# A change to a kernel

A Trainium2 kernel in raw Bass. Each change is traced through the code before it is run; then its result is given, and at the end why.

## The inputs

The reference program's inputs, by name, type and shape:

~~~text
x: float32 [8, 256, 128]
ctx_1024: float32 [8, 512, 128]
mask_SxS2_bk1: bool [256, 512]
L0_attn_Wq: float32 [128, 128]
L0_attn_bq: float32 [128]
L0_attn_Wk: float32 [128, 128]
L0_attn_bk: float32 [128]
L0_attn_Wv: float32 [128, 128]
L0_attn_bv: float32 [128]
L0_attn_Wo: float32 [128, 128]
L0_attn_bo: float32 [128]
L0_xattn_q_w: float32 [128, 128]
L0_xattn_q_b: float32 [128]
L0_xattn_k_w: float32 [128, 128]
L0_xattn_k_b: float32 [128]
L0_xattn_v_w: float32 [128, 128]
L0_xattn_v_b: float32 [128]
L0_xattn_o_w: float32 [128, 128]
L0_xattn_o_b: float32 [128]
L0_ffn_Wg: float32 [128, 8]
L0_ffn_bg: float32 [8]
L0_ffn_We: float32 [8, 128, 128]
L0_ffn_be: float32 [8, 128]
L1_attn_w_in: float32 [384, 128]
L1_attn_b_in: float32 [384]
L1_attn_w_out: float32 [128, 128]
L1_attn_b_out: float32 [128]
L1_xattn_Wq: float32 [128, 128]
L1_xattn_Wk: float32 [128, 128]
L1_xattn_Wv: float32 [128, 128]
L1_xattn_Wo: float32 [128, 128]
L1_xattn_lambda_param: float32 []
L1_xattn_ln1_g: float32 [128]
L1_xattn_ln1_b: float32 [128]
L1_xattn_ln2_g: float32 [128]
L1_xattn_ln2_b: float32 [128]
L1_xattn_ffn_w1: float32 [128, 512]
L1_xattn_ffn_b1: float32 [512]
L1_xattn_ffn_w2: float32 [512, 128]
L1_xattn_ffn_b2: float32 [128]
L1_ffn_w_up: float32 [512, 128]
L1_ffn_w_down: float32 [128, 512]
~~~

## The kernel

This version passes the check below. Parts that the changes do not touch are left out, as marked.

~~~python
from contextlib import ExitStack
import numpy as np
import concourse.bass as bass
from concourse import mybir
F32 = mybir.dt.float32
BF16 = mybir.dt.bfloat16
U8 = mybir.dt.uint8
ALU = mybir.AluOpType
ACT = mybir.ActivationFunctionType
AX = mybir.AxisListType
P = 128
B, S, D, SK = 8, 256, 128, 512
TQ, TK = S // P, SK // P
NE, FF = 8, 512
FC = FF // P
PARTS = 3
Q_OF = (0, 1, 2, 0, 1, 0)
K_OF = (0, 1, 0, 2, 0, 1)
NPROD = len(Q_OF)
NEG_MAX = -1.0e30
NEG_EXP = -3.0e38
LN_EPS, DEN_EPS, RMS_EPS = 1e-5, 1e-6, 1e-8
VW = 32
HEADS = (16, 16, 16, 8)
HD = tuple(D // h for h in HEADS)
KEYS = (S, SK, S, SK)
GROUPS = tuple(h // 4 for h in HEADS)
SCALE = (1.0, 8 ** -0.5, 8 ** -0.5, 16 ** -0.5)
MAX_UNITS = (0, 8, 4, 8)
KEEP_AFTER = (0, 4, 2, 4)
EXP_UNITS = (2, 8, 4, 8)
PHASES = range(4)
MAX_ROWS = 4 * PARTS
CUT = 2
FIRST_STEPS = (((("load", 0), ("load", 1), ("to0", 0), ("pause", 8), ("core", 0, 0, (0, 4)), ("to1", 0)),),)
STEPS = (
    ((("pause", 8), ("core", 1, 0, (0, CUT))), (("to0", 1),)),
    ((("core", 0, 1, (0, 4)),),),
    ((("core", 1, 0, (CUT, 4)),), (("to1", 1),)),
    ((("core", 1, 1, (0, 4)),), (("to2", 0),)),
    ((("core", 2, 0, (0, 4)),), (("to2", 1),)),
    ((("pause", 8), ("core", 2, 1, (0, 4))), (("to3", 0),)),
    ((("core", 3, 0, (0, 2)),), (("next load", 0), ("to3", 1))),
    ((("core", 3, 1, (0, 2)),), (("next load", 1), ("end", 0))),
    ((("next to0", 0), ("pause", 8), ("next core", 0, 0, (0, 4)), ("next to1", 0)), (("end", 1),)),
)
TICKS = {"load": 1, "to0": 17, "to1": 21, "to2": 42, "to3": 21, "end": 36}
CHAIN_TIME = {"load": 0.1, "to0": 14, "to1": 22, "to2": 45, "to3": 20, "end": 48}
CORE_TIME = (13, 60, 28, 35)
CORE_LATE = 2
W_COLS = {}
_at = 0
for _n, _w in (("q0", D), ("k0", D), ("v0", D), ("o0", D), ("q1", D), ("k1", D), ("v1", D), ("o1", D),
               ("gate", NE), ("experts", NE * D), ("q2", D), ("k2", D), ("v2", D), ("o2", D),
               ("q3", D), ("k3", D), ("v3", D), ("o3", D), ("ffn1", FF), ("ffn2", FF),
               ("up", FF), ("down", FF)):
    W_COLS[_n] = (_at, _at + _w)
    _at += _w
W_TOTAL = _at
W_LOADS = (0, W_COLS["q1"][0], W_COLS["q2"][0], W_COLS["up"][0], W_TOTAL)
C_COLS = {n: i for i, n in enumerate(("q0", "k0", "q1", "k1", "q2", "k2", "zero", "ffn1"))}
C_TOTAL = C_COLS["ffn1"] + FC
R_COLS = {}
_at = 0
for _n, _w in (("v0", D), ("o0", D), ("v1", D), ("o1", D), ("v2", D), ("o2", D), ("ln1_g", D),
               ("ln1_b", D), ("ln2_g", D), ("ln2_b", D), ("ffn2", D), ("gate", NE), ("lambda", 1)):
    R_COLS[_n] = (_at, _at + _w)
    _at += _w
R_TOTAL = _at
CORES = [i[1:] for step in STEPS for lane in step for i in lane if i[0].endswith("core")]
def unit_starts(units, all_at_once=False):
    at, found = 0, {}
    for p, s, groups in CORES:
        if all_at_once:
            found[p, s, groups] = found[p, s, (0, CUT)] if groups[0] else at
            at += 0 if groups[0] else GROUPS[p] * units[p]
        else:
            found[p, s, groups] = at - groups[0] * units[p]
            at += (groups[1] - groups[0]) * units[p]
    return found, at, GROUPS[0] * units[0]
MAX_START, MAX_TOTAL, MAX_FIRST = unit_starts([n + 1 if n else 0 for n in MAX_UNITS], True)
EXP_START, EXP_TOTAL, EXP_FIRST = unit_starts(EXP_UNITS)
OUT_START, OUT_TOTAL, OUT_FIRST = unit_starts((1, 1, 1, 1))
assert not (EXP_FIRST % 4 or EXP_TOTAL % 4 or OUT_FIRST % 2 or OUT_TOTAL % 2 or MAX_FIRST % 2 or MAX_TOTAL % 2)
def core_order(p):
    n1, n2, ng = MAX_UNITS[p], EXP_UNITS[p], GROUPS[p]
    if not n1:
        return [("exp", g, i) for g in range(ng) for i in range(n2)]
    out = [("max", 0, i) for i in range(n1)]
    if ng > 1:
        out += [("max", 1, i) for i in range(3)] + [("turn", 0)] + [("max", 1, i) for i in range(3, n1)]
    for g in range(ng):
        ahead = [("max", g + 2, i) for i in range(n1)] if g + 2 < ng else []
        if g + 1 < ng:
            ahead.insert(0, ("turn", g + 1))
        for i in range(n2):
            out.append(("exp", g, i))
            take = len(ahead) * (i + 1) // n2 - len(ahead) * i // n2
            at = len(ahead) * i // n2
            out += ahead[at:at + take]
    return out
def core_blocks(p, groups):
    order = core_order(p)
    lo, hi = (order.index(("exp", g, 0)) if 0 < g < GROUPS[p] else (0, len(order))[g > 0] for g in groups)
    return order[lo:hi], sum(b[0] != "exp" for b in order[:lo])
def weave(lanes):
    at = [next(lane, None) for lane in lanes]
    while any(t is not None for t in at):
        i = min((t, i) for i, t in enumerate(at) if t is not None)[1]
        at[i] = next(lanes[i], None)
def decoder(nc, x, ctxT, maskq, maskk, weights, columns, rows_in, experts_bias, out):
    with ExitStack() as ctx:
        def sb(name, shape, dt=F32):
            return ctx.enter_context(nc.sbuf_tensor(name, shape, dt))
        def psum(name, shape, dt=F32):
            return ctx.enter_context(nc.psum_tensor(name, shape, dt))
        def sem(name):
            return ctx.enter_context(nc.semaphore(name))
        def pair(name):
            return [sem(f"{name}_{s}") for s in range(2)]
        W = sb("W", [P, W_TOTAL])
        col = sb("col", [P, C_TOTAL])
        rows = sb("rows", [P, R_TOTAL])
        ebias = sb("ebias", [NE, D])
# ... lines 125 to 145 left out
        X = [sb(f"X{s}", [P, TQ, D]) for s in range(2)]
        qn = [sb(f"qn{s}", [P, TQ, D]) for s in range(2)]
        QS = [sb(f"QS{s}", [P, 8, S], BF16) for s in range(2)]
# ... lines 149 to 152 left out
        OT = [sb(f"OT{s}", [P, 4, S]) for s in range(2)]
        KV = [sb(f"KV{s}", [P, 16, VW]) for s in range(2)]
# ... lines 155 to 158 left out
        nm = [sb(f"nm{s}", [P, TQ, 16, PARTS], BF16) for s in range(2)]
        mrow = [sb(f"mrow{s}", [12, 4, S], BF16) for s in range(2)]
        stats = [sb(f"stats{s}", [P, TQ, 6]) for s in range(2)]
        mv = [sb(f"mv{s}", [P, TQ, 2]) for s in range(2)]
# ... lines 163 to 168 left out
        parts = [sb(f"parts{s}", [P, NPROD, S + SK], BF16) for s in range(2)]
        rest = sb("rest", [P, S + SK])
        kTM = sb("kTM", [P, P])
        rden = sb("rden", [P, TQ * 16])
        An = [sb(f"An{s}", [P, TQ, D]) for s in range(2)]
        AT = [sb(f"AT{s}", [P, S]) for s in range(2)]
# ... lines 175 to 180 left out
        cmp_eq = sb("cmp_eq", [P, TQ * NE, NE])
        rank = sb("rank", [P, TQ, NE])
        gate = sb("gate", [P, TQ, NE])
        gateT = sb("gateT", [NE, S])
        acc = sb("acc", [P, TQ, D])
        f1 = sb("f1", [P, FC, S])
        sq = sb("sq", [P, FC, S])
        ssum = sb("ssum", [P, TQ])
        rms = sb("rms", [P, TQ])
        irms = sb("irms", [P, TQ])
        junk = sb("junk", [P, 2, SK], BF16)
        probs = sb("probs", [P, 4, FF])
        bounce = [nc.dram_tensor(f"bounce{s}", (NPROD, P, S + SK), BF16, kind="Internal").ap() for s in range(2)]
        mb = psum("mb", [P, 2, 512])
        eb = psum("eb", [P, 2, 512])
        ob = psum("ob", [P, 2, 512])
        side = psum("side", [P, 2, 512])
        w_in = [sem(f"w_in{i}") for i in range(len(W_LOADS) - 1)]
        const_in = sem("const_in")
        pool_const, dve_const, pe_const, act_const = sem("pool_const"), sem("dve_const"), sem("pe_const"), sem("act_const")
        dve_step, act_step, pool_step, pe_step = sem("dve_step"), sem("act_step"), sem("pool_step"), sem("pe_step")
        x_in, ctx_in, x_out = pair("x_in"), pair("ctx_in"), pair("x_out")
        ln_stats, ln_rstd, ln_rows, ln_turned, hT_ready = (pair(n) for n in ("ln_stats", "ln_rstd", "ln_rows", "ln_turned", "hT_ready"))
        proj_done, exp_in, xs_act, xs_ready, v_ready, split_done = (pair(n) for n in ("proj_done", "exp_in", "xs_act", "xs_ready", "v_ready", "split_done"))
        bounce_in, stack_in, mrow_in = pair("bounce_in"), pair("stack_in"), pair("mrow_in")
        k_turned, kTM_ready, kv_done, kv_ready = (pair(n) for n in ("k_turned", "kTM_ready", "kv_done", "kv_ready"))
        first_part, spread = pair("first_part"), pair("spread")
        nm_ready, qk_raw = pair("nm_ready"), pair("qk_raw")
        max_scores, max_used = sem("max_scores"), sem("max_used")
        exp_scores, probs_ready, av_done = sem("exp_scores"), sem("probs_ready"), sem("av_done")
        ks16_made = sem("ks16_made")
        out_kept = sem("out_kept")
        o_turned, an_ready, an_turned, at_ready, o_proj = (pair(n) for n in ("o_turned", "an_ready", "an_turned", "at_ready", "o_proj"))
        x_updated = pair("x_updated")
        gate_done, gate_ready, gateT_done, gateT_ready, experts_done, experts_used, moe_bias = (
            pair(n) for n in ("gate_done", "gate_ready", "gateT_done", "gateT_ready", "experts_done", "experts_used", "moe_bias"))
        gexp_in, gexp_out = pair("gexp_in"), pair("gexp_out")
        ffn_h, ffn_act, ffn_y = pair("ffn_h"), pair("ffn_act"), pair("ffn_y")
        rms_sum, rms_root = pair("rms_sum"), pair("rms_root")
        sq_ready, sq_sum = pair("sq_ready"), pair("sq_sum")
        def w(name, lo=0, n=None):
            a, b = W_COLS[name]
            return W[:, a + lo:(a + lo + n) if n else b]
        def row(name):
            return rows[:, R_COLS[name][0]:R_COLS[name][1]]
        def c(name, i=0):
            return col[:, C_COLS[name] + i:C_COLS[name] + i + 1]
        def stack_rows(p, h, extra=0):
            if p == 3:
                return slice(0, NPROD * 16 + extra), h
            half = h % 4 // 2
            return slice(64 * half, 64 * half + NPROD * 8 + extra), h // 4 * 2 + h % 2
        KS = (KS8, KS8, KS8, KS16)
        V = (V8, V8, V8, V16)
        end_side = (side, mb)
        PAIRS = B // 2
        LAST = LOOPS = PAIRS - 1
        counts = dict(chain_counts)
        def wait_alone(eng):
            eng.nop(nofuse=True)
        class Chain:
            def __init__(self, name, eng, sem_):
                self.name, self.eng, self.sem = name, eng, sem_
                self.n, self.before, self.it = 0, 0, None
            def enter(self, it):
                self.before, self.n, self.it = self.n, 0, it
                self.total = counts.get(self.name, 1)
            def leave(self):
                chain_counts[self.name] = self.n
                self.n += self.before + (LOOPS - 1) * self.n
                self.it = None
            def done(self, ins):
                self.n += 1
                ins.then_inc(self.sem, 1)
            def wait(self):
                if self.it is None:
                    self.eng.wait_ge(self.sem, self.n)
                else:
                    self.eng.wait_ge(self.sem, self.it * self.total + (self.before + self.n))
            def link(self, ins, plain=False):
                self.done(ins)
                self.wait()
                if plain:
                    wait_alone(self.eng)
        def lane_of(items, it, start, core, chain_of, before_loop):
            at = start
            for name, *key in items:
# ... lines 268 to 272 left out
                if name == "core":
                    p, s, groups = key
                    blocks, n_max = core_blocks(p, groups)
                    took = CORE_TIME[p] * (groups[1] - groups[0]) / GROUPS[p]
                    steps = len(blocks)
                    body = core(s, p, groups, blocks, n_max, now, *((0, 0, 0) if before_loop else bases(it, p, s, groups)))
                else:
# ... lines 280 to 284 left out
        def run_steps(steps, it, core, chain_of):
            for lanes in steps:
                lanes = [[i for i in lane if it is not LAST or not i[0].startswith("next")] for lane in lanes]
                weave([lane_of(items, it, CORE_LATE if len(lanes) > 1 and items and items[0][0] == "core" else 0,
                               core, chain_of, steps is FIRST_STEPS) for items in lanes])
        def bases(it, p, s, groups):
            key = p, s, groups
            return (it * MAX_TOTAL + (MAX_FIRST + MAX_START[key]), it * EXP_TOTAL + (EXP_FIRST + EXP_START[key]),
                    it * OUT_TOTAL + (OUT_FIRST + OUT_START[key]))
        def outs_kept(it, p, s):
            if (p, s) == (0, 0):
                return it * OUT_TOTAL + (GROUPS[0] + 2)
            start = [v for k, v in OUT_START.items() if k[:2] == (p, s)][-1]
            return it * OUT_TOTAL + (OUT_FIRST + start + GROUPS[p] + 2)
        def program(eng, chain, core, chain_of):
            run_steps(FIRST_STEPS, 0, core, chain_of)
            with eng.Fori(0, LOOPS) as it:
                if chain:
                    chain.enter(it)
                run_steps(STEPS, it, core, chain_of)
            if chain:
                chain.leave()
            run_steps(STEPS, LAST, core, chain_of)
        block = ctx.enter_context(nc.Block())
        NORMS = 8
        TURNED = 6
        TURN_OF = {0: 0, 1: 1, 2: 2, 3: 3, 4: 4, 5: 5, 7: 6}
        NT = len(TURN_OF)
        @block.sync
        def _(sp):
            sp.dma_start(col[:], columns).then_inc(const_in, 16)
            sp.dma_start(rows[:], rows_in.to_broadcast([P, R_TOTAL])).then_inc(const_in, 16)
            sp.dma_start(W[:, W_LOADS[0]:W_LOADS[1]], weights[:, W_LOADS[0]:W_LOADS[1]]).then_inc(w_in[0], 16)
            sp.dma_start(maskq8[:], maskq.rearrange("(t p) k -> p t k", p=P)).then_inc(const_in, 16)
            sp.dma_start(maskk8[:], maskk.rearrange("(t p) q -> p t q", p=P)).then_inc(const_in, 16)
            sp.dma_start(ebias[:], experts_bias).then_inc(const_in, 16)
            for i in range(1, len(W_LOADS) - 1):
                sp.dma_start(W[:, W_LOADS[i]:W_LOADS[i + 1]], weights[:, W_LOADS[i]:W_LOADS[i + 1]]).then_inc(w_in[i], 16)
            def load(s, it):
                if not isinstance(it, int):
                    sp.wait_ge(x_updated[s], it * 5 - 4)
                    wait_alone(sp)
                    sp.wait_ge(proj_done[s], it * 8)
                sp.dma_start(X_in[s][:], x[bass.ds(it * 2 + s, 1)].rearrange("o (t p) d -> p (o t) d", p=P)).then_inc(x_in[s], 16)
                sp.dma_start(cT[s][:], ctxT[bass.ds(it * 2 + s, 1)].rearrange("o p t -> p (o t)")).then_inc(ctx_in[s], 16)
            def stack(s, p, it):
                width = S + KEYS[p]
                sp.wait_ge(split_done[s], it * 4 + (p + 1))
                sp.wait_ge(spread[s], it * 4 + (p + 1))
                sp.dma_start(bounce[s].rearrange("c p t -> p c t")[:, :, 0:width], parts[s][:, :, 0:width]).then_inc(bounce_in[s], 16)
                sp.wait_ge(bounce_in[s], it * 64 + 16 * (p + 1))
                back = bounce[s].rearrange("c (d h) t -> (c d) h t", h=HEADS[p])
                halves = 1 if p == 3 else 2
                if p == 3:
                    sp.wait_ge(ks16_made, 2)
                for r in range(halves):
                    to = slice(64 * r, 64 * r + NPROD * HD[p])
                    sp.dma_start(QS[s][to], back[:, r::halves, 0:S]).then_inc(stack_in[s], 16)
                    sp.dma_start(KS[p][s][to, :, 0:KEYS[p]], back[:, r::halves, S:width]).then_inc(stack_in[s], 16)
            def core(s, p, groups, blocks, n_max, it, max_base, exp_base, out_base):
                for b, (kind, g, *_) in enumerate(blocks):
                    yield b
                    n_max += kind != "exp"
                    if kind != "turn":
                        continue
                    sp.wait_ge(max_used, max_base + (n_max + 2))
                    for r in range(1 if p == 3 else 2):
                        at, n_slots = (NPROD * 16, 4) if p == 3 else (64 * r + NPROD * 8, 2)
                        sp.dma_start(QS[s][at:at + MAX_ROWS, n_slots * g:n_slots * (g + 1), :],
                                     mrow[s][:, g, :].unsqueeze(1).to_broadcast([MAX_ROWS, n_slots, S])).then_inc(mrow_in[s], 16)
            def chain_of(name, s, it):
                if name == "load":
                    yield 0
                    load(s, it)
                elif name == "end":
                    yield 35
                    sp.wait_ge(x_updated[s], it * 5 + 5)
                    sp.dma_start(out[bass.ds(it * 2 + s, 1)].rearrange("o (t p) d -> p (o t) d", p=P), X[s][:]).then_inc(x_out[s], 16)
                else:
                    yield TICKS[name] - 3
                    stack(s, int(name[2:]), it)
            program(sp, None, core, chain_of)
            for s in range(2):
                sp.wait_ge(x_out[s], PAIRS * 16 + 16)
        @block.gpsimd
        def _(pool):
            chain = Chain("pool", pool, pool_step)
            def select(out_, op, fill, pattern, mult):
                chain.link(nc.gpsimd.affine_select(out=out_, in_=out_, compare_op=op, fill=fill, base=0,
                                                   pattern=pattern, channel_multiplier=mult))
            def select_box(out_, pattern, base):
                chain.link(nc.gpsimd.affine_select(out=out_, in_=out_, compare_op=ALU.is_ge, fill=0.0, base=base,
                                                   pattern=pattern, channel_multiplier=1))
                chain.link(nc.gpsimd.affine_select(out=out_, in_=out_, compare_op=ALU.is_gt, fill=0.0, base=PARTS - base,
                                                   pattern=[[-a_, n_] for a_, n_ in pattern], channel_multiplier=-1))
            for t, v in ((ident, 0.0), (identb, 0.0), (tri, 1.0), (head_of, 0.0), (first, 1.0),
                         (winq_add, 0.0), (wink_add, 0.0), (ones_col, 1.0), (own_max, 1.0), (own_max16, 1.0)):
                chain.done(nc.gpsimd.memset(t[:], v))
            for i, v in enumerate((-0.5, 0.5, -1.0, RMS_EPS)):
                chain.link(nc.gpsimd.memset(constant[:, i, :], v))
            select(ident[:], ALU.not_equal, 1.0, [[-1, P]], 1)
# ... lines 386 to 401 left out
            def power(out_, in_, i):
                return nc.gpsimd.tensor_tensor(out_, in_, constant[:, i, :], ALU.pow)
            def root(s, it, k):
                pool.wait_ge(ln_stats[s], it * NORMS + (k + 1))
                power(rstd[s][:], var_eps[s][:], 0).then_inc(ln_rstd[s], 1)
            def root_and_rms(s, it, k):
                pool.wait_ge(ln_stats[s], it * NORMS + (k + 1))
                power(rstd[s][:], var_eps[s][:], 0)
                chain.link(power(rms[:], mv[s][:, :, 1], 1))
                chain.link(nc.gpsimd.tensor_tensor(rms[:], rms[:], rstd[s][:], ALU.mult))
                chain.link(nc.gpsimd.tensor_tensor(rms[:], rms[:], constant[:, 3, :], ALU.add))
                chain.link(power(rms[:], rms[:], 2))
                nc.gpsimd.tensor_tensor(rstd[s][:], rms[:], rstd[s][:], ALU.mult).then_inc(ln_rstd[s], 1)
            def rms_of(s, it, k):
                pool.wait_ge(rms_sum[s], it + 1)
                chain.link(power(rms[:], ssum[:], 1))
                chain.link(nc.gpsimd.tensor_tensor(rms[:], rms[:], constant[:, 3, :], ALU.add))
                power(irms[:], rms[:], 2).then_inc(rms_root[s], 1)
            def core(s, p, groups, blocks, n_max, it, max_base, exp_base, out_base):
                yield from range(len(blocks))
            def chain_of(name, s, it):
                for hop, f, k in {"load": (), "to0": ((1, root, 0),), "to1": ((7, root, 1),), "to2": ((7, root, 2), (27, root, 3)),
                                  "to3": ((7, root, 4),),
                                  "end": ((6, root, 5), (14, root, 6), (17, root_and_rms, 7), (32, rms_of, 0))}[name]:
                    yield hop
                    f(s, it, k)
            program(pool, chain, core, chain_of)
        @block.tensor
        def _(pe):
            pe.wait_ge(pool_const, 2)
# ... lines 432 to 435 left out
            pe.wait_ge(dve_const, 1)
            def turn(s, it, k, src):
                pe.wait_ge(ln_rows[s], it * NT + (TURN_OF[k] + 1))
                for t in range(TQ):
                    ins = nc.tensor.transpose((end_side[s] if k in (5, 7) else side)[:, 0, t * P:(t + 1) * P], src[:, t, :], ident[:])
                ins.then_inc(ln_turned[s], 1)
            def project(s, it, p):
                pe.wait_ge(hT_ready[s], it * NT + (TURN_OF[(0, 1, 3, 4)[p]] + 1))
                nc.tensor.matmul(side[:, 0, 0:S], w(f"q{p}"), hT[s][:], start=True, stop=True)
                if KEYS[p] == SK:
                    pe.wait_ge(ctx_in[s], it * 16 + 16)
                    ins = nc.tensor.matmul(side[:, 1, :], w(f"k{p}"), cT[s][:], start=True, stop=True)
                else:
                    ins = nc.tensor.matmul(side[:, 0, S:2 * S], w(f"k{p}"), hT[s][:], start=True, stop=True)
                ins.then_inc(proj_done[s], 1)
            def project_v(s, it, p):
                if KEYS[p] == SK:
                    pe.wait_ge(xs_act[s], it * 4 + (p + 1))
                    src, vb = cT[s], side[:, 0, :]
                else:
                    src, vb = hT[s], side[:, 1, :]
                for t in range(KEYS[p] // P):
                    ins = nc.tensor.matmul(vb[:, t * D:(t + 1) * D], src[:, t * P:(t + 1) * P], w(f"v{p}"), start=True, stop=True)
                ins.then_inc(proj_done[s], 1)
            def core(s, p, groups, blocks, n_max, it, max_base, exp_base, out_base):
                ks, v = KS[p][s], V[p][s]
                n1, n2 = MAX_UNITS[p] + 1, EXP_UNITS[p]
                at_zero = isinstance(exp_base, int) and exp_base == 0
                pending = []
                def av(g, i):
                    u = g * n2 + i
                    pe.wait_ge(probs_ready, exp_base + (u + 1))
                    if i == 0:
# ... lines 469 to 492 left out
                for b, blk in enumerate(blocks):
                    yield b
                    if b == 0 and groups[0] == 0:
                        pe.wait_ge(stack_in[s], it * STACK_TOTAL + STACK_UPTO[p])
                        pe.wait_ge(v_ready[s], it * 4 + (p + 1))
                        if p == 0:
                            pe.wait_ge(kv_ready[s], it + 1)
                    if blk[0] == "max":
                        _, g, i = blk
                        pe.wait_ge(max_used, max_base + (n_max + 1))
                        bank = mb[:, n_max % 2, :]
                        if p == 2:
                            r, slot = stack_rows(p, 4 * g + i)
                            nc.tensor.matmul(bank[:, 0:P], QS[s][r, slot, 0:P], ks[r, slot, 0:P], start=True, stop=True)
                            ins = nc.tensor.matmul(bank[:, P:3 * P], QS[s][r, slot, P:2 * P], ks[r, slot, 0:S], start=True, stop=True)
                        else:
                            r, slot = stack_rows(p, 4 * g + i // 2)
                            t = i % 2
                            ins = nc.tensor.matmul(bank, QS[s][r, slot, t * P:(t + 1) * P], ks[r, slot, :], start=True, stop=True)
                        ins.then_inc(max_scores, 1)
                        n_max += 1
                    elif blk[0] == "turn":
                        _, g = blk
                        pe.wait_ge(nm_ready[s], it * GRP_TOTAL + (GRP_START[p] + g + 1))
                        pe.wait_ge(max_used, max_base + (n_max + 1))
                        dst = mb[:, n_max % 2, :].bitcast(BF16)
                        for t in range(TQ):
                            ins = nc.tensor.transpose(dst[0:MAX_ROWS, t * P:(t + 1) * P],
                                                      nm[s][:, t, 4 * g:4 * g + 4, :].rearrange("p h c -> p (h c)"), identb[:])
                        ins.then_inc(max_scores, 1)
                        n_max += 1
                    else:
                        _, g, i = blk
                        u = g * n2 + i
                        if n1 > 1 and i == 0:
                            pe.wait_ge(mrow_in[s], it * MROW_TOTAL + MROW_UPTO[p][g])
                        if not at_zero or u >= 2:
                            pe.wait_ge(probs_ready, exp_base + (u - 1))
                        bank = eb[:, u % 2, :]
                        if p == 0:
                            for j in (2 * i, 2 * i + 1):
                                r, slot = stack_rows(p, 4 * g + j)
                                for t in range(TQ):
                                    at = ((j % 2) * TQ + t) * P
                                    ins = nc.tensor.matmul(bank[:, at:at + P], ks[r, slot, t * P:(t + 1) * P], QS[s][r, slot, t * P:(t + 1) * P],
                                                           start=True, stop=True)
                        elif p == 2:
                            kt = i // 2
                            n = (S, P)[kt]
                            part = bank[:, 0:2 * n]
                            nc.tensor.matmul(part.rearrange("p (j q) -> p j q", j=2), identb[:],
                                             wink_add[:].rearrange("p a q -> p (a q)")[:, 0:n].unsqueeze(1).to_broadcast([P, 2, n]),
                                             start=True, stop=False, skip_group_check=True)
                            for j in (2 * (i % 2), 2 * (i % 2) + 1):
                                r, slot = stack_rows(p, 4 * g + j, MAX_ROWS)
                                ins = nc.tensor.matmul(part[:, (j % 2) * n:(j % 2 + 1) * n], ks[r, slot, kt * P:(kt + 1) * P], QS[s][r, slot, S - n:S],
                                                       start=False, stop=True, skip_group_check=True)
                        else:
                            kt = i // 2
                            if p == 1:
                                nc.tensor.matmul(bank.rearrange("p (j q) -> p j q", j=2), identb[:],
                                                 maskk_add[:, kt:kt + 1, :].to_broadcast([P, 2, S]), start=True, stop=False, skip_group_check=True)
                            for j in (2 * (i % 2), 2 * (i % 2) + 1):
                                r, slot = stack_rows(p, 4 * g + j, MAX_ROWS)
                                ins = nc.tensor.matmul(bank[:, (j % 2) * S:(j % 2 + 1) * S], ks[r, slot, kt * P:(kt + 1) * P], QS[s][r, slot, :],
                                                       start=(p == 3), stop=True, skip_group_check=(p == 1))
                        ins.then_inc(exp_scores, 1)
                        pending.append((g, i))
                        if len(pending) == 4:
                            av(*pending.pop(0))
                            av(*pending.pop(0))
                for unit in pending:
                    av(*unit)
            def take(s, it, p, at):
                k = (0, 1, 3, 4)[p]
                yield at + 3
                turn(s, it, k, qn[s] if p == 3 else hn[s])
                yield at + 5
                project(s, it, p)
                yield at + 7
                project_v(s, it, p)
            def finish(s, it, p):
# ... lines 575 to 577 left out
                for t in range(TQ):
                    for g in range(GROUPS[p]):
                        ins = nc.tensor.transpose(bank[:, t, g * P:(g + 1) * P], OT[s][:, g, t * P:(t + 1) * P], ident[:])
                ins.then_inc(o_turned[s], 1)
# ... lines 582 to 591 left out
            def experts(s, it):
                yield 9
                turn(s, it, 2, hn[s])
                yield 11
                pe.wait_ge(hT_ready[s], it * NT + (TURN_OF[2] + 1))
# ... lines 597 to 616 left out
            def hidden(s, it, name, k, n_th):
                pe.wait_ge(hT_ready[s], it * NT + (TURN_OF[k] + 1))
                for n in range(FC):
                    ins = nc.tensor.matmul(end_side[s][:, 1 - n // 2, (n % 2) * S:(n % 2 + 1) * S], w(name, n * P, P), hT[s][:], start=True, stop=True)
                    if n % 2:
                        ins.then_inc(ffn_h[s], 1)
            def out_of_hidden(s, it, name, n_th):
                pe.wait_ge(ffn_act[s], it * 2 + n_th)
                for t in range(TQ):
                    for n in range(FC):
                        ins = nc.tensor.matmul(end_side[s][:, 0, t * D:(t + 1) * D], f1[:, n, t * P:(t + 1) * P], w(name, n * D, D), start=(n == 0), stop=(n == FC - 1))
                ins.then_inc(ffn_y[s], 1)
            def after_the_chain_before(name, s, it):
                if name == "to0" and s == 0:
                    if not isinstance(it, int):
                        pe.wait_ge(x_updated[0], it * 5)
                elif name == "to0":
                    pe.wait_ge(split_done[0], it * 4 + 2)
                elif name in ("to2", "to3"):
                    pe.wait_ge(split_done[1 - s], it * 4 + (int(name[2:]) + s))
                elif (name, s) == ("end", 0):
                    pe.wait_ge(split_done[1], it * 4 + 4)
            def chain_of(name, s, it):
                if name != "load":
                    yield 0
                    after_the_chain_before(name, s, it)
                if name == "to0":
                    yield from take(s, it, 0, 0)
                    yield 9
                    pe.wait_ge(xs_ready[s], it + 1)
                    nc.tensor.transpose(side[:, 0, 0:P], xs[s][:, S:S + P], ident[:]).then_inc(k_turned[s], 1)
                    yield 12
                    pe.wait_ge(kTM_ready[s], it + 1)
                    pe.wait_ge(v_ready[s], it * 4 + 1)
                    nc.tensor.matmul(side[:, 1, :], kTM[:], V8[s][:, 0, :, :].rearrange("p h e -> p (h e)"), start=True, stop=True).then_inc(kv_done[s], 1)
                elif name == "to1":
                    yield from finish(s, it, 0)
                    yield from take(s, it, 1, 6)
                elif name == "to2":
                    yield from finish(s, it, 1)
                    yield from experts(s, it)
                    yield from take(s, it, 2, 26)
                elif name == "to3":
                    yield from finish(s, it, 2)
                    yield from take(s, it, 3, 6)
                elif name == "end":
                    yield from finish(s, it, 3)
                    yield 8
                    turn(s, it, 5, qn[s])
                    yield 10
                    hidden(s, it, "ffn1", 5, 1)
                    yield 12
                    out_of_hidden(s, it, "ffn2", 1)
                    yield 22
                    turn(s, it, 7, hn[s])
                    yield 24
                    hidden(s, it, "up", 7, 2)
                    yield 26
                    out_of_hidden(s, it, "down", 2)
                    yield 29
                    pe.wait_ge(sq_ready[s], it + 1)
                    for t in range(TQ):
                        for n in range(FC):
                            ins = nc.tensor.matmul(end_side[s][:, 1, t:t + 1], sq[:, n, t * P:(t + 1) * P], ones_col[:, 0:1], start=(n == 0), stop=(n == FC - 1))
                    ins.then_inc(sq_sum[s], 1)
                    if s:
                        yield 36
                        pe.wait_ge(x_updated[s], it * 5 + 5)
            program(pe, None, core, chain_of)
        @block.scalar
        def _(act):
# ... lines 688 to 694 left out
            for s in range(2):
                nc.scalar.copy(KS16[s][:], own_max16[:].unsqueeze(2).to_broadcast([P, 8, SK])).then_inc(ks16_made, 1)
            act.wait_ge(dve_const, 1)
            def turned(s, it, k):
                act.wait_ge(ln_turned[s], it * NT + (TURN_OF[k] + 1))
                nc.scalar.copy(hT[s][:], (end_side[s] if k in (5, 7) else side)[:, 0, 0:S]).then_inc(hT_ready[s], 1)
            def first_parts(s, p):
                n = S + KEYS[p]
                nc.scalar.copy(parts[s][:, 0, 0:n], xs[s][:, 0:n]).then_inc(first_part[s], 1)
                nc.scalar.copy(parts[s][:, 3:6:2, 0:S], xs[s][:, 0:S].unsqueeze(1).to_broadcast([P, 2, S]))
                nc.scalar.copy(parts[s][:, 2:5:2, S:n], xs[s][:, S:n].unsqueeze(1).to_broadcast([P, 2, KEYS[p]])).then_inc(spread[s], 1)
            def take(s, it, p, at):
                yield at + 4
                turned(s, it, (0, 1, 3, 4)[p])
# ... lines 709 to 727 left out
            def core(s, p, groups, blocks, n_max, it, max_base, exp_base, out_base):
                n2 = EXP_UNITS[p]
                at_zero = isinstance(exp_base, int) and exp_base == 0
                def keep_outputs(g):
                    act.wait_ge(av_done, exp_base + (g + 1) * n2)
                    nc.scalar.copy(OT[s][:, g, :], ob[:, g % 2, 0:S]).then_inc(out_kept, 1)
                for b, (kind, g, *rest_) in enumerate(blocks):
# ... lines 735 to 754 left out
            def finish(s, it, p):
                yield 3
                act.wait_ge(an_turned[s], it * 4 + (p + 1))
                nc.scalar.copy(AT[s][:], (end_side[s] if p == 3 else side)[:, 0, 0:S]).then_inc(at_ready[s], 1)
            def chain_of(name, s, it):
                if name == "to0":
                    yield from take(s, it, 0, 0)
                elif name == "to1":
                    yield from finish(s, it, 0)
                    yield from take(s, it, 1, 6)
                elif name == "to2":
                    yield from finish(s, it, 1)
                    yield 10
                    turned(s, it, 2)
                    yield 13
                    act.wait_ge(gexp_in[s], it + 1)
                    for t in range(TQ):
                        ins = nc.scalar.activation(gp[:, t, :], gl[:, t, :], ACT.Exp, bias=gm[:, t:t + 1], accum_out=gsum[:, t:t + 1])
                    ins.then_inc(gexp_out[s], 1)
                    yield 17
                    act.wait_ge(gateT_done[s], it + 1)
                    nc.scalar.copy(gateT[:], side[0:NE, 0, 0:S]).then_inc(gateT_ready[s], 1)
                    yield from take(s, it, 2, 26)
                elif name == "to3":
                    yield from finish(s, it, 2)
                    yield from take(s, it, 3, 6)
                elif name == "end":
                    yield from finish(s, it, 3)
                    yield 9
                    turned(s, it, 5)
                    yield 11
                    for n in range(FC):
                        if n % 2 == 0:
                            act.wait_ge(ffn_h[s], it * 4 + (n // 2 + 1))
                        ins = nc.scalar.activation(f1[:, n, :], end_side[s][:, 1 - n // 2, (n % 2) * S:(n % 2 + 1) * S], ACT.Relu, bias=c("ffn1", n))
                    ins.then_inc(ffn_act[s], 1)
                    yield 23
                    turned(s, it, 7)
                    yield 25
                    for n in range(0, FC, 2):
                        act.wait_ge(ffn_h[s], it * 4 + (n // 2 + 3))
                        ins = nc.scalar.activation(f1[:, n:n + 2, :].rearrange("p a t -> p (a t)"), end_side[s][:, 1 - n // 2, :], ACT.Gelu)
                    ins.then_inc(ffn_act[s], 1)
                    yield 27
                    act.wait_ge(ffn_act[s], it * 2 + 2)
                    nc.scalar.activation(sq[:], f1[:], ACT.Square).then_inc(sq_ready[s], 1)
            program(act, None, core, chain_of)
        @block.vector
        def _(dve):
            chain = Chain("dve", dve, dve_step)
            link, done = chain.link, chain.done
            V_ = nc.vector
# ... lines 807 to 834 left out
            def stats_of(s, src):
                for t in range(TQ):
                    ins = V_.bn_stats(stats[s][:, t, :], src[:, t, :])
                link(ins, plain=True)
                for t in range(TQ):
                    ins = V_.bn_aggr(mv[s][:, t, :], stats[s][:, t, :])
                link(ins)
                V_.tensor_scalar(var_eps[s][:], mv[s][:, :, 1], LN_EPS, None, ALU.add).then_inc(ln_stats[s], 1)
            def norm(s, it, k, src, dst, at):
                stats_of(s, src)
                yield at + 2
                dve.wait_ge(ln_rstd[s], it * NORMS + (k + 1))
                for t in range(TQ):
                    ins = V_.tensor_scalar(dst[:, t, :], src[:, t, :], mv[s][:, t, 0:1], rstd[s][:, t:t + 1], ALU.subtract, ALU.mult)
                norm_last.append(ins)
            norm_last = []
            def take(s, it, p, at):
                keys, heads, hd = KEYS[p], HEADS[p], HD[p]
                tk = keys // P
# ... lines 854 to 860 left out
                if p == 0:
                    yield at + 8
                    dve.wait_ge(xs_act[s], it * 4 + 1)
                    link(V_.tensor_scalar(rs[:], rs[:], 0.0, None, ALU.max))
                    V_.scalar_tensor_tensor(xs[s][:, 0:2 * S], es[:], 1.0, rs[:], ALU.min, ALU.add).then_inc(xs_ready[s], 1)
                yield at + (11 if p == 0 else 8)
                dve.wait_ge(proj_done[s], it * 8 + (2 * p + 2))
# ... lines 868 to 885 left out
                if p == 0:
                    dve.wait_ge(kv_done[s], it + 1)
                    V_.tensor_tensor(KV[s][:], side[:, 1, :].rearrange("p (h e) -> p h e", h=16),
                                     own[:].unsqueeze(2).to_broadcast([P, 16, VW]), ALU.mult).then_inc(kv_ready[s], 1)
            def core(s, p, groups, blocks, n_max, it, max_base, exp_base, out_base):
                n2 = EXP_UNITS[p]
                at_zero = isinstance(exp_base, int) and exp_base == 0
                for b, blk in enumerate(blocks):
                    yield b
                    if p == 0:
# ... lines 896 to 900 left out
                        V_.tensor_tensor(probs[:, u % 4, :].rearrange("p (j q) -> p j q", j=4), eb[:, u % 2, :].rearrange("p (j q) -> p j q", j=4),
                                         tri[:].unsqueeze(1).to_broadcast([P, 4, P]), ALU.mult).then_inc(probs_ready, 1)
                    elif blk[0] == "max":
                        _, g, i = blk
# ... lines 905 to 915 left out
                        else:
                            h, t = 4 * g + i // 2, i % 2
                            ins = V_.tensor_reduce(mx[s][:, t, h:h + 1], bank, AX.X, ALU.max)
                        ins.then_inc(max_used, 1)
                        n_max += 1
                        if i == MAX_UNITS[p] - 1:
                            dve.wait_ge(max_used, max_base + (n_max + 2))
                            m = mx[s][:, :, 4 * g:4 * g + 4]
# ... lines 924 to 929 left out
                            V_.tensor_tensor(n[2], r, n[1], ALU.subtract).then_inc(nm_ready[s], 1)
                    elif blk[0] == "turn":
                        _, g = blk
                        dve.wait_ge(max_scores, max_base + (n_max + 1))
                        V_.tensor_copy(mrow[s][:, g, :], mb[:, n_max % 2, :].bitcast(BF16)[0:MAX_ROWS, 0:S]).then_inc(max_used, 1)
                        n_max += 1
            def finish(s, it, p):
# ... lines 937 to 939 left out
                dve.wait_ge(o_turned[s], it * 4 + (p + 1))
                n = GROUPS[p] * 4
                o = bank[:, :, 0:n * VW].rearrange("p t (h e) -> p t h e", h=n)
                r = rden[:, 0:TQ * n].rearrange("p (t h) -> p t h", t=TQ)
# ... lines 944 to 950 left out
                for t in range(TQ):
                    ins = V_.tensor_tensor(An[s][:, t, :].rearrange("p (h d) -> p h d", h=heads), o[:, t, :, 0:hd],
                                           r[:, t, :].unsqueeze(2).to_broadcast([P, n, hd]), ALU.mult)
                ins.then_inc(an_ready[s], 1)
                if p < 3:
                    if p == 0:
                        dve.wait_ge(x_out[s], it * 16 + 16)
                    link(V_.tensor_tensor(X[s][:], (X_in if p == 0 else X)[s][:], row(f"o{p}").unsqueeze(1).to_broadcast([P, TQ, D]), ALU.add))
                yield 5
                dve.wait_ge(o_proj[s], it * 4 + (p + 1))
# ... lines 961 to 965 left out
            def norm_affine(s, it, k, src, centred, g, dst, b, at):
                stats_of(s, src)
                for t in range(TQ):
                    ins = V_.scalar_tensor_tensor(centred[:, t, :], src[:, t, :], mv[s][:, t, 0:1], row(g), ALU.subtract, ALU.mult)
                link(ins)
                yield at + 2
                dve.wait_ge(ln_rstd[s], it * NORMS + (k + 1))
                for t in range(TQ):
                    ins = V_.scalar_tensor_tensor(dst[:, t, :], centred[:, t, :], rstd[s][:, t:t + 1], b(t), ALU.mult, ALU.add)
                norm_last.append(ins)
            def experts(s, it):
                yield 6
# ... lines 978 to 982 left out
                link(V_.tensor_tensor(gl[:], side[:, 1, 0:TQ * NE].rearrange("p (t e) -> p t e", t=TQ),
                                      row("gate").unsqueeze(1).to_broadcast([P, TQ, NE]), ALU.add))
                V_.tensor_reduce(gm[:], gl[:], AX.X, ALU.max, negate=True).then_inc(gexp_in[s], 1)
                yield 14
                dve.wait_ge(gexp_out[s], it + 1)
                link(V_.reciprocal(grec[:], gsum[:]))
                link(V_.tensor_tensor(gp[:], gp[:], grec[:].unsqueeze(2).to_broadcast([P, TQ, NE]), ALU.mult))
                flat = gp[:].rearrange("p t e -> p (t e)")
                for t in range(TQ):
                    pj = gp[:, t:t + 1, :].to_broadcast([P, NE, NE])
                    pe_ = gp[:, t, :].unsqueeze(2).to_broadcast([P, NE, NE])
                    sl = slice(t * NE, (t + 1) * NE)
                    V_.tensor_tensor(cmp_gt[:, sl, :], pj, pe_, ALU.is_gt)
                    ins = V_.tensor_tensor(cmp_eq[:, sl, :], pj, pe_, ALU.is_equal)
                link(ins)
                eq = cmp_eq[:].rearrange("p (t e) j -> p t e j", t=TQ)
                link(V_.tensor_tensor(eq, eq, first[:].unsqueeze(1).to_broadcast([P, TQ, NE, NE]), ALU.mult))
                link(V_.tensor_tensor(cmp_gt[:], cmp_gt[:], cmp_eq[:], ALU.add))
                link(V_.tensor_reduce(rank[:].rearrange("p t e -> p (t e)"), cmp_gt[:], AX.X, ALU.add))
                link(V_.scalar_tensor_tensor(gate[:].rearrange("p t e -> p (t e)"), rank[:].rearrange("p t e -> p (t e)"), 2.0, flat, ALU.is_lt, ALU.mult))
                link(V_.tensor_reduce(gsum[:], gate[:], AX.X, ALU.add))
                link(V_.reciprocal(grec[:], gsum[:]))
                V_.tensor_tensor(gate[:], gate[:], grec[:].unsqueeze(2).to_broadcast([P, TQ, NE]), ALU.mult).then_inc(gate_ready[s], 1)
                yield 19
                dve.wait_ge(moe_bias[s], it + 1)
# ... lines 1008 to 1022 left out
            def chain_of(name, s, it):
                if name == "to0":
                    yield from take(s, it, 0, 0)
                elif name == "to1":
                    yield from finish(s, it, 0)
                    yield from take(s, it, 1, 6)
                elif name == "to2":
                    yield from finish(s, it, 1)
                    yield from experts(s, it)
                    yield from take(s, it, 2, 26)
                elif name == "to3":
                    yield from finish(s, it, 2)
                    yield from take(s, it, 3, 6)
                elif name == "end":
                    yield from finish(s, it, 3)
                    yield from norm_affine(s, it, 5, acc, hn[s], "ln1_g", qn[s], lambda t: row("ln1_b"), 5)
                    norm_last.pop().then_inc(ln_rows[s], 1)
                    dve.wait_ge(ln_rows[s], it * NT + (TURN_OF[5] + 1))
                    link(V_.tensor_tensor(acc[:], qn[s][:], row("ffn2").unsqueeze(1).to_broadcast([P, TQ, D]), ALU.add))
                    link(V_.tensor_tensor(X[s][:], X[s][:], row("ln2_b").unsqueeze(1).to_broadcast([P, TQ, D]), ALU.add))
                    yield 13
                    dve.wait_ge(ffn_y[s], it * 2 + 1)
                    link(V_.tensor_tensor(acc[:], acc[:], end_side[s][:, 0, 0:S].rearrange("p (t d) -> p t d", t=TQ), ALU.add))
                    yield from norm_affine(s, it, 6, acc, hn[s], "ln2_g", X[s], lambda t: X[s][:, t, :], 13)
                    norm_last.pop().then_inc(x_updated[s], 1)
                    dve.wait_ge(x_updated[s], it * 5 + 4)
                    yield 16
                    yield from norm(s, it, 7, X[s], hn[s], 16)
                    norm_last.pop().then_inc(ln_rows[s], 1)
                    yield 31
                    dve.wait_ge(sq_sum[s], it + 1)
                    V_.tensor_scalar(ssum[:], end_side[s][:, 1, 0:TQ], 1.0 / FF, None, ALU.mult).then_inc(rms_sum[s], 1)
                    yield 33
                    dve.wait_ge(rms_root[s], it + 1)
                    for t in range(TQ):
                        ins = V_.scalar_tensor_tensor(X[s][:, t, :], end_side[s][:, 0, t * D:(t + 1) * D], irms[:, t:t + 1], X[s][:, t, :], ALU.mult, ALU.add)
                    ins.then_inc(x_updated[s], 1)
            program(dve, chain, core, chain_of)
GRP_START, MROW_UPTO, STACK_UPTO = [], [], []
GRP_TOTAL = MROW_TOTAL = STACK_TOTAL = 0
for _p in PHASES:
    _halves = 1 if _p == 3 else 2
    GRP_START.append(GRP_TOTAL)
    GRP_TOTAL += GROUPS[_p] if MAX_UNITS[_p] else 0
    MROW_UPTO.append([MROW_TOTAL + 16 * _halves * (_g + 1) for _g in range(GROUPS[_p] if MAX_UNITS[_p] else 0)])
    MROW_TOTAL += 16 * _halves * len(MROW_UPTO[-1])
    STACK_TOTAL += 16 * 2 * _halves
    STACK_UPTO.append(STACK_TOTAL)
chain_counts = {}
def in_order(w, heads):
    w = w.reshape(heads, D // heads, -1)
    if heads == 16:
        w = w.reshape(4, 2, 2, D // heads, -1).transpose(0, 2, 1, 3, 4).reshape(heads, D // heads, -1)
    return w.transpose(1, 0, 2).reshape(D, -1)
def kernel(**a):
    import concourse.bacc as bacc
    from concourse.bass_utils import run_bass_kernel_spmd
    a = {k: np.asarray(v) for k, v in a.items()}
    def turned(w, heads):
        return in_order(w, heads).T
    def chunks(w):
        return w.reshape(FC, P, D).transpose(1, 0, 2).reshape(P, FC * D)
    wi, bi = a["L1_attn_w_in"], a["L1_attn_b_in"]
    parts = {
        "q0": turned(a["L0_attn_Wq"], 16), "k0": turned(a["L0_attn_Wk"], 16), "v0": a["L0_attn_Wv"].T, "o0": a["L0_attn_Wo"].T,
        "q1": turned(a["L0_xattn_q_w"], 16), "k1": turned(a["L0_xattn_k_w"], 16), "v1": a["L0_xattn_v_w"].T, "o1": a["L0_xattn_o_w"].T,
        "gate": a["L0_ffn_Wg"], "experts": a["L0_ffn_We"].transpose(2, 0, 1).reshape(D, NE * D),
        "q2": turned(wi[0:D], 16), "k2": turned(wi[D:2 * D], 16), "v2": wi[2 * D:].T, "o2": a["L1_attn_w_out"].T,
        "q3": turned(a["L1_xattn_Wq"].T, 8), "k3": turned(a["L1_xattn_Wk"].T, 8), "v3": a["L1_xattn_Wv"], "o3": a["L1_xattn_Wo"],
        "ffn1": a["L1_xattn_ffn_w1"], "ffn2": chunks(a["L1_xattn_ffn_w2"]),
# ... lines 1093 to 1118 left out
    def program():
        nc = bacc.Bacc("TRN2", target_bir_lowering=False, num_devices=1)
        args = [nc.dram_tensor(f"{k}_dram", v.shape, mybir.dt.from_np(v.dtype), kind="ExternalInput").ap() for k, v in arrays.items()]
        args.append(nc.dram_tensor("out_dram", (B, S, D), F32, kind="ExternalOutput").ap())
        decoder(nc, *args)
        return nc
    program()
    nc = program()
    r = run_bass_kernel_spmd(nc, [{f"{k}_dram": v for k, v in arrays.items()}], core_ids=[0])
    return r.results[0]["out_dram"]
~~~

## The check

Each version is built for the chip and then run in the instruction-level simulator with its race detector on. The run must end, and the outputs must be finite and agree with the reference within bounds. A version can fail by a data race, a semaphore race, a deadlock, NaN or inf, wrong values, a read of memory that it has not written, or a refusal by the build. The simulator fills memory that was never written with NaN and refuses most reads of bytes that still belong to an earlier tile. The race detector takes semaphore waits and drains, with what follows from them, as order. Queue order serves between TensorE's matmuls and transposes, except in the row-tile case below; on another engine it does not order a compute instruction's write after an earlier compute instruction's read, whatever the distance. It also counts as data races, when nothing orders them, two engines on one PSUM bank and 32-partition quadrant, reads included; two matmuls from different row tiles of one tiling mode into one bank and quadrant; and two Pool instructions in which different Q7 cores both read or both write the same 16 partitions, the cores being counted from each operand's start partition. A wait on an engine's compute instruction covers its earlier compute instructions. Most reads of SBUF or PSUM bytes last written under another tensor's name are refused, padding included.

## Change 1, to the kernel above

~~~diff
--- before.py
+++ after.py
@@ -30,6 +30,8 @@
 KEEP_AFTER = (0, 4, 2, 4)
 EXP_UNITS = (2, 8, 4, 8)
 PHASES = range(4)
+MAX_AHEAD = (0, 2, 3, 2)
+TURN_AFTER, TURN_BEFORE = 3, 3
 MAX_ROWS = 4 * PARTS
 CUT = 2
 FIRST_STEPS = (((("load", 0), ("load", 1), ("to0", 0), ("pause", 8), ("core", 0, 0, (0, 4)), ("to1", 0)),),)
@@ -84,20 +86,21 @@
 assert not (EXP_FIRST % 4 or EXP_TOTAL % 4 or OUT_FIRST % 2 or OUT_TOTAL % 2 or MAX_FIRST % 2 or MAX_TOTAL % 2)
 def core_order(p):
     n1, n2, ng = MAX_UNITS[p], EXP_UNITS[p], GROUPS[p]
+    exps = [("exp", g, i) for g in range(ng) for i in range(n2)]
     if not n1:
-        return [("exp", g, i) for g in range(ng) for i in range(n2)]
-    out = [("max", 0, i) for i in range(n1)]
-    if ng > 1:
-        out += [("max", 1, i) for i in range(3)] + [("turn", 0)] + [("max", 1, i) for i in range(3, n1)]
+        return exps
+    maxima = []
     for g in range(ng):
-        ahead = [("max", g + 2, i) for i in range(n1)] if g + 2 < ng else []
-        if g + 1 < ng:
-            ahead.insert(0, ("turn", g + 1))
-        for i in range(n2):
-            out.append(("exp", g, i))
-            take = len(ahead) * (i + 1) // n2 - len(ahead) * i // n2
-            at = len(ahead) * i // n2
-            out += ahead[at:at + take]
+        maxima += [("max", g, i) for i in range(n1)]
+        if g:
+            maxima.insert(len(maxima) - n1 + TURN_AFTER, ("turn", g - 1))
+    maxima.append(("turn", ng - 1))
+    n = min(MAX_AHEAD[p], ng) * n1 + min(MAX_AHEAD[p], ng) - 1
+    out, rest, room = maxima[:n], maxima[n:], (ng - 1) * n2 - TURN_BEFORE
+    for u, block in enumerate(exps):
+        out.append(block)
+        at, to = (min(len(rest) * v // room, len(rest)) for v in (u, u + 1))
+        out += rest[at:to]
     return out
 def core_blocks(p, groups):
     order = core_order(p)
~~~

### Trace

**Step 1. Hunks.** Hunk 1 adds the constants `MAX_AHEAD = (0, 2, 3, 2)` and `TURN_AFTER, TURN_BEFORE = 3, 3`. No buffer is added. Hunk 2 rewrites `core_order`: the order of "max", "turn" and "exp" blocks for p = 1, 2, 3. Every engine's `core` walks that order, and `core_blocks` derives the cut and `n_max` from it. Touched through it: banks of `mb` (by `n_max % 2`), `mx`, `nm`, `mrow`, the extra rows of `QS`, and semaphores `max_scores`, `max_used`, `nm_ready`, `mrow_in`.

**Step 2. The order for p = 1** (n1 = 8, n2 = 8, ng = 4). `maxima` has 32 max and 4 turns. For g = 1 the insert goes to 16 - 8 + 3 = 11, so turn 0 follows max(1,2). Turn 1 follows max(2,2), turn 2 follows max(3,2), and turn 3 is last. n = 2·8 + 1 = 17, so the prefix is max 0 (8), max(1,0..2), turn 0, max(1,3..7), the same as before. `rest` has 19 entries with turn 1 at index 3, turn 2 at 12 and turn 3 at 18; room = 24 - 3 = 21.
After exp u, 19(u+1)//21 entries are out. Turn 1 comes after u = 4 (95//21 = 4), turn 2 after u = 14 (285//21 = 13), turn 3 after u = 20. The consumers exp(1,0), exp(2,0), exp(3,0) are u = 8, 16, 24, so each turn precedes its use.

**Step 3. The order for p = 2** (n1 = 4, n2 = 4, ng = 4). `MAX_AHEAD` is 3, so n = 12 + 2 = 14. The prefix is max(0,0..3), max(1,0..2), turn 0, max(1,3), max(2,0..2), turn 1, max(2,3). `rest` is max(3,0..2), turn 2, max(3,3), turn 3; room = 9. Turn 2 comes after u = 5 (36//9 = 4) and turn 3 after u = 8 (54//9 = 6). Before exp(2,0) and exp(3,0), at u = 8 and 12, their turns are out. Here two turns, 0 and 1, now stand ahead of exp(0,0); the old order put turn 1 just after exp(0,0).

**Step 4. The order for p = 3** (n1 = 8, n2 = 8, ng = 2). n = 17, `rest` is only turn 1, room = 5, and turn 1 comes after u = 4. exp(1,0) is u = 8. Closed.

**Step 5. Does the cut of p = 1 keep the counts?** `core_blocks(1, (2, 4))` starts at exp(2,0), u = 16. Out before it are 17 + 304//21 = 17 + 14 = 31 non-exp blocks, against 35 before. Five remain: max(3,4..7) and turn 3. `unit_starts(..., True)` gives both halves the same base, and `n_max` comes in as 31. Between the halves only core(0,1) runs, and `MAX_UNITS[0]` is 0, so nothing else moves `max_used`. The total stays 36. The moved max blocks read `QS[0]` and `KS8` of s = 0, while the lanes between are to0 and to1 of s = 1. The cut is consistent.

**Step 6. Can the max pipeline block or collide in `mb`?** PE waits `max_used, max_base + (n_max + 1)` before each block, and DVE waits for `max_used` at n_max + 2 once all its own reductions are counted, which agrees with an initial 2. Block j reuses a bank only after block j - 2 is consumed, in any order of kinds. For turn g, PE waits `nm_ready ... GRP_START[p] + g + 1`. DVE makes it at max(g,n1-1), which precedes turn g in every order: for p = 2, turn 1 comes four blocks after max(1,3). All engines share one block list, so no wait points forward. No deadlock is seen, and the bank rule holds.

**Step 7. Do `mx`, `nm` and `mrow` lose data with more groups ahead?** `mx[s][:, t, h:h + 1]`, `nm[s][:, t, 4 * g:4 * g + 4, :]` and `mrow[s][:, g, :]` are indexed by head or group, so several groups ahead do not share bytes. The scratch in the left-out DVE lines is used on that one engine and cannot be judged.

**Step 8. Does `mrow_in` still tell which group has landed?** SP on a turn does only `sp.wait_ge(max_used, max_base + (n_max + 2))`, then for p = 2 two DMAs (r = 0, 1), each `.then_inc(mrow_in[s], 16)`. PE at exp(g,0) does `pe.wait_ge(mrow_in[s], it * MROW_TOTAL + MROW_UPTO[p][g])`. For p = 1 each turn adds 32, four groups make 128, so MROW_UPTO[2] = [160, 192, 224, 256].

In the old order turn 1 stood behind exp(0,0) on PE. Its transpose, and so the `max_used` that SP waits for, came only after PE had seen 160. Group 0's DMAs had therefore landed before group 1's were issued.

In the new p = 2 order, trip it = 0, s = 0: SP issues turn 0's two DMAs (128 → 160 when complete). Then turn 1's `max_used` arrives from PE's transpose and DVE's copy into `mrow`. Neither waits on `mrow_in`: PE's first wait on it is at exp(0,0), after turn 1 and max(2,3). SP issues turn 1's two DMAs, and all four can be in flight on `mrow_in[0]`.

**Step 9. Does some other line order them?** On SP, a `stack` could stand between, with waits on `split_done`, `spread` and `bounce_in`, but none is on `mrow_in`. On DVE and PE the blocks between are max(1,3) and max(2,0..2), and none of their waits is on `mrow_in`. The shared SP queue does not help: the Trainium skill's DMA page says completion is not FIFO per issuing engine, and that two DMAs in flight sharing one semaphore let the earlier wait pass on increments of the later DMA. That is exactly 160: for instance, part of group 0's 32 plus part of group 1's. exp(0,0) would then read `QS[0]` extra rows of slots 0 and 1 that may not have landed. This is followed to a failure.

**Step 10. Other turns.** p = 1: turn 1 (after u = 4) stands behind exp(0,0), turn 2 (after u = 14) behind exp(1,0) at u = 8, turn 3 (after u = 20) behind exp(2,0) at u = 16. p = 2: turn 2 (after u = 5) is behind exp(1,0) at u = 4, which waits for 192; turn 3 (after u = 8) is behind exp(2,0). p = 3: turn 1 is behind exp(0,0). In all of these the previous group has been waited for, so only the pair of turns 0 and 1 in phase 2 is open.

**Step 11. Weighing.** Space and operands do not change, the counts close, and no deadlock shows. The one fault is the wait on `mrow_in` for group 0 of phase 2, which increments of two groups can meet. No schedule orders them, and it first occurs in core(2,0) of the loop's first trip. The data race on `QS` rows follows from the same hole, but the ambiguous wait is met first. The forecast is a semaphore race.

Verdict before the run: it fails with a semaphore race (chance of passing: 8 in 100).

### Result

The version failed with a semaphore race.

~~~text
SemaphoreRace: SP (I-176) increments semaphore 145:mrow_in_0 from 160 to 176 and is not ordered after PE (I-2158)'s wait for it >= 160, which can be met by SP (I-171) (incremented it to 144), SP (I-172) (incremented it to 160) and also by SP (I-172) (incremented it to 160) and this update: on hardware the wait may pass after either.
~~~

## Trying a fix

Steps 8 and 9 found this: SP I-171 and I-172 carry group 0 from 128 to 160, and turn 1's I-176 may supply part of what PE I-2158 awaits. `MAX_AHEAD[2] = 3` exposed it. Ordering turns on SP keeps the new block order.

~~~diff
--- before.py
+++ after.py
@@ -351,4 +351,6 @@
                     if kind != "turn":
                         continue
+                    if g:
+                        sp.wait_ge(mrow_in[s], it * MROW_TOTAL + MROW_UPTO[p][g - 1])
                     sp.wait_ge(max_used, max_base + (n_max + 2))
                     for r in range(1 if p == 3 else 2):
~~~

Before issuing group g's copies, SP waits for the full count of group g - 1, so I-176 comes after the increments that PE's 160 counts. The guard covers phases 1 to 3 and both sequences, and adds no increment or space. SP waits only for copies it already issued, so no cycle arises. What remains is a fault hidden by the first, perhaps in the left-out DVE scratch lines of the reordered maxima; that risk looks small. Chance of passing: 86 in 100.

The patched version passed the check.

The pass confirms that waiting for group g - 1's full `mrow_in` count before group g's copies closes the reported race, though the patched version was not run on a chip. It cures the fault and keeps the new block order. It gives up the overlap between two groups' copies, and SP's later work can be held behind that wait. In phases 1 and 3, which no run tested alone, PE's own waits already held the next turn back.

## Why change 1 failed

The rule comes from the message and from the Trainium skill's DMA page: two DMAs in flight on one semaphore can let the earlier wait pass. Before the change, turn 1 followed exp(0,0), so its transpose, and the `max_used` that SP needs, came only after PE saw 160. A chip can be harmed: 12 rows on both the source and the destination side give k = 12 by that page, so the sequencer posts 4 of each 16 at once, and exp(0,0) could read stale `QS` rows (not run).

The trace in hindsight. Steps 8 and 9 decided it.

Recounted, and these hold: 14 entries in the phase 2 prefix, turns 2 and 3 after u = 5 and 8, and 31 blocks before the cut of phase 1.

The result does not test step 10's claim that only this pair is open, since the patch guards every later turn, but the printed order supports it. Step 6's initial `max_used` of 2 and the part of step 7 on DVE scratch rest on left-out lines. The stale `QS` read of steps 9 and 11 was not run; the patched version does not have it, since group 1's copies are issued only after group 0's have landed.

To carry over. When a reorder lets a second group's DMAs be issued before the first group's wait, check whether both increment one semaphore. If they do, the second group's increments must be ordered after that wait or after the increments that it counts; either is enough. An interleaved consumer that used to hold the second group back may have been the only order.
